# A change to a kernel

A Trainium2 kernel in raw Bass. Each change is traced through the code before it is run; then its result is given, and at the end why.

## The inputs

From the reference program:

~~~python
kernel_name = 'mk_adj_ffn_d2_adj_256_98c791'
~~~

The reference program's inputs, by name, type and shape:

~~~text
x: float32 [64, 256, 256]
adj: float32 [64, 256, 256]
nodemask: float32 [64, 256]
L0_gnn_W: float32 [256, 256]
L0_gnn_b: float32 [256]
L0_ffn_sW1: float32 [256, 256]
L0_ffn_sb1: float32 [256]
L0_ffn_sW2: float32 [256, 128]
L0_ffn_sb2: float32 [128]
L0_ffn_sW3: float32 [128, 256]
L0_ffn_sb3: float32 [256]
L0_ffn_eW1: float32 [4, 256, 128]
L0_ffn_eb1: float32 [4, 128]
L0_ffn_eW2: float32 [4, 128, 64]
L0_ffn_eb2: float32 [4, 64]
L0_ffn_eW3: float32 [4, 64, 256]
L0_ffn_eb3: float32 [4, 256]
L0_ffn_gW: float32 [256, 4]
L0_ffn_gb: float32 [4]
L1_gnn_W: float32 [256, 256]
L1_gnn_b: float32 [256]
L1_ffn_router_w: float32 [8, 256]
L1_ffn_w1: float32 [8, 256, 256]
L1_ffn_b1: float32 [8, 256]
L1_ffn_w2: float32 [8, 256, 256]
L1_ffn_b2: float32 [8, 256]
~~~

## The kernel

This version passes the check below. Parts that the changes do not touch are left out, as marked.

~~~python
from contextlib import ExitStack
import numpy as np
import concourse.bass as bass
from concourse import mybir
fp32 = mybir.dt.float32
f32r = mybir.dt.float32r
bf16 = mybir.dt.bfloat16
i32 = mybir.dt.int32
ALU = mybir.AluOpType
ACT = mybir.ActivationFunctionType
AX = mybir.AxisListType
P = 128
GRAPHS, N, D = 64, 256, 256
TOK = GRAPHS * N
T = 4
PT = T * P
PAIRS = GRAPHS // 2
RING = 4
KD = D // P
E0, E1 = 4, 8
# ... lines 21 to 25 left out
NJ = TOK // P + E1
TILES = 2 * NJ
# ... lines 28 to 54 left out
JOBS = [
    ("xT0k0", 0), ("xT0k1", 1), ("ATg0", 0), ("ATg1", 1), ("T0g0", 0), ("T0g1", 1), ("M0g0", 0), ("M0g1", 1),
    ("xT1k0", 2), ("xT1k1", 3), ("GL", 7), ("S1m0", 2), ("S1m1", 3), ("S2", 7), ("E1e0", 2), ("E1e1", 3),
    ("E1e2", 2), ("EP0", 7), ("E1e3", 3), ("CBT", 7), ("EP1", 7), ("G0", 2), ("G1", 3), ("O1g0", 7), ("O1g1", 2),
# ... lines 59 to 61 left out
SPLIT = {j for j, _ in JOBS if j[:2] in ("xT", "AT", "T0", "T1", "S1", "S2", "E1") and not j.startswith("xT3")}
BANK, USE, HI_USE, USES, HI_USES = {}, {}, {}, [0] * 8, [0] * 8
for _j, _b in JOBS:
    USES[_b] += 1
    BANK[_j], USE[_j] = _b, USES[_b]
# ... lines 67 to 73 left out
    W0[_n] = (_at, _c)
    _at += _c
W0_COLS = _at
# ... lines 77 to 85 stand in the diff
            return ctx.enter_context(nc.semaphore(name))
        def keep(name, shape, dt=fp32, stack=ctx):
            return stack.enter_context(nc.sbuf_tensor(name, shape, dt))
        cst = keep("cst", [P, C_ALL])
        ones_r = keep("ones_r", [P, PT], f32r)
# ... lines 91 to 100 left out
        gb = keep("gb", [P, E0])
        gWp = keep("gWp", [P, KD, 2 * E0], f32r)
        base = keep("base", [P, R])
# ... lines 104 to 109 stand in the diff
        cnt_i = keep("cnt_i", [P, 3 * R], i32)
        cnt_f = keep("cnt_f", [P, 4 * R])
        pay = [keep(f"pay_{s}", [P, T, ROW]) for s in range(2)]
        idx = [keep(f"idx_{s}", [P, 2, T], i32) for s in range(2)]
        stage_stack = ExitStack()
        stage = keep("stage", [P, W0_COLS], fp32, stage_stack)
        bstage = keep("bstage", [P, B0_COLS], fp32, stage_stack)
        btmp = keep("btmp", [P, B0_COLS], f32r, stage_stack)
        ostage = keep("ostage", [16, D], fp32, stage_stack)
# ... lines 119 to 127 stand in the diff
            return keep(name, shape, dt, A)
        xnY = ka("xnY", [P, T, D])
        xThY, xTlY = ka("xThY", [P, KD, PT], f32r), ka("xTlY", [P, KD, PT], f32r)
# ... lines 131 to 151 stand in the diff
        rs = {q: ka("rs" + q, [P, 16]) for q in "0123"}
        deg, dz, nz = ka("deg", [P, T]), ka("dz", [P, T]), ka("nz", [P, T])
        dsc = [ka(f"dsc_{s}", [P, 3, T]) for s in range(RING)]
        ch = {n: ka("ch_" + n, [P, 2 * T, E1]) for n in ("lg", "key", "ex", "pr", "r1", "oh1", "r2", "oh2", "msk", "w", "c")}
        cs = {n: ka("cs_" + n, [P, 2 * T]) for n in ("m", "s", "rs", "a", "b", "m2", "s2", "rs2")}
# ... lines 157 to 162 stand in the diff
        tab_f = keep("tab_f", [P, 2 * TILES], fp32, C)
        packs_i = keep("packs_i", [P, TILES // PACK], i32, C)
        packs_f = keep("packs_f", [P, TILES // PACK], fp32, C)
# ... lines 166 to 172 stand in the diff
        HALF_UNIT = NJ // UT
        isel = [kc(f"isel_{u}", [P, UT, 2], i32) for u in range(U)]
        g = [kc(f"g_{u}", [P, UT, ROW]) for u in range(U)]
        gTh = [kc(f"gTh_{v}", [P, UT * D], f32r) for v in range(V2)]
        gTl = [kc(f"gTl_{v}", [P, UT * D], f32r) for v in range(V2)]
        hf = [kc(f"hf_{v}", [P, UT * D]) for v in range(V2)]
        hTh = [kc(f"hTh_{v}", [P, UT * D], f32r) for v in range(V2)]
        hTl = [kc(f"hTl_{v}", [P, UT * D], f32r) for v in range(V2)]
        ysb = [kc(f"ysb_{u}", [P, UT, D]) for u in range(U)]
        w1l = kc("w1l", [P, E1 * WC], f32r)
        mstage = w1l[:, :].bitcast(fp32)
        w1h = kc("w1h", [P, E1 * WC], f32r)
        scratch = [kc(n, [P, NJ, E1]) for n in ("ends_before", "jumps")]
        C.close()
        ps = [ctx.enter_context(nc.psum_tensor(f"bank{b}", [P, 512], fp32)) for b in range(8)]
        bank_full = [sem(f"bank_full{b}") for b in range(8)]
        hi_done = [sem(f"hi_done{b}") for b in range(8)]
        bank_free = [sem(f"bank_free{b}") for b in range(8)]
        w_loaded, w_hi, w_ready = sem("w_loaded"), sem("w_hi"), sem("w_ready")
        mb_kept = sem("mb_kept")
        bias_loaded, o_copied = sem("bias_loaded"), sem("o_copied")
        misc = sem("setup_steps")
        x_loaded, adj_loaded = [sem(f"x_loaded{s}") for s in range(RING)], [sem(f"adj_loaded{s}") for s in range(2)]
        deg_ready = sem("deg_ready")
        var_ready = {q: sem("var_ready" + q) for q in "0123"}
        rstd_ready = {q: sem("rstd_ready" + q) for q in "0123"}
        xn_ready = {q: sem("xn_ready" + q) for q in "0123"}
        nb_steps = sem("power_steps")
        scale_ready = sem("scale_ready")
        x1_ready, x3_ready = sem("x1_ready"), sem("x3_ready")
        shift_ready, exp_ready, diff_ready, exp2_ready, cb_ready = (sem(s) for s in ("shift_ready", "exp_ready", "diff_ready", "exp2_ready", "cb_ready"))
        gated, gh_ready = sem("gated"), sem("gh_ready")
        mask_ready, idx_ready = sem("mask_ready"), sem("idx_ready")
        choice_steps, dz_ready = sem("choice_steps"), sem("dz_ready")
        pow_ready = {q: sem("pow_ready" + q) for q in "0123"}
        st_ready, mv_ready = {q: sem("st_ready" + q) for q in "0123"}, {q: sem("mv_ready" + q) for q in "0123"}
        scattered = [sem(f"scattered{s}") for s in range(2)]
# ... lines 210 to 216 stand in the diff
        rows_full, gT_hi, gT_lo = sem("rows_full"), sem("gT_hi"), sem("gT_lo")
        hid_full, hf_ready = sem("hid_full"), sem("hf_ready")
# ... lines 219 to 225 stand in the diff
            turn, a_turn, first = n
            return first * per + k if a_turn == 0 else turn * (a_turn * per) + (first * per + k)
        def ago(n, d):
            return n[0], n[1], n[2] - d
        def slot(n, ring=RING):
            return n[2] % ring
        def rows_of(n, per, count):
            return bass.ds(val(n, per, 0), count)
        def w0(half, name, lo, cols):
            c0, _ = W0[name]
            return (w0h, w0l)[half][:, c0 + lo:c0 + lo + cols]
# ... lines 237 to 240 left out
        def loaded(engine, table, first, count, most):
            return nc.values_load_multi_w_load_instructions(table[0:1, bass.ds(first, count)], engines=(engine,), min_val=0, max_val=most)[1]
        STEPS = PAIRS + RING - 1
        FIRST = RING
        TURNS = (PAIRS - 1 - FIRST) // RING
# ... lines 246 to 289 left out
        def _(sp):
# ... lines 291 to 293 left out
            kp = lambda ap: ap.rearrange("(k p) n -> p k n", p=P)
            k2 = lambda ap, k: ap.rearrange("p (k n) -> p k n", k=k)
            sp.dma_start(k2(col("g0"), KD), kp(a["g0W"])).then_inc(w_loaded, 16)
            sp.dma_start(k2(col("g1"), KD), kp(a["g1W"])).then_inc(w_loaded, 16)
            sp.dma_start(k2(col("sW1"), KD), kp(a["sW1"])).then_inc(w_loaded, 16)
            sp.dma_start(k2(col("sW2"), KD), kp(a["sW2"])).then_inc(w_loaded, 16)
            sp.dma_start(col("sW3"), a["sW3"]).then_inc(w_loaded, 16)
            sp.dma_start(k2(col("eW3"), 2), a["eW3"].rearrange("(b e) g o -> (e g) b o", b=2)).then_inc(w_loaded, 16)
            sp.dma_start(k2(col("gW"), KD), kp(a["gW"])).then_inc(w_loaded, 16)
            for e in range(E0):
                sp.dma_start(k2(col("eW1")[:, e * D:(e + 1) * D], KD), kp(a["eW1"][e])).then_inc(w_loaded, 16)
# ... lines 305 to 308 left out
            sp.dma_start(rW[:, :, :], kp(a["rW"])).then_inc(w_loaded, 16)
            def load(n):
                rows = rows_of(n, PT, PT)
                sp.dma_start(x[slot(n)][:, :, :], a["x"][rows, :].rearrange("(t p) f -> p t f", p=P)).then_inc(x_loaded[slot(n)], 16)
            def load_adj(n):
                rows = rows_of(n, PT, PT)
                sp.dma_start(adj[slot(n, 2)][:, :, :], a["adj"][rows, :].rearrange("(t p) f -> p t f", p=P)).then_inc(adj_loaded[slot(n, 2)], 16)
# ... lines 316 to 319 left out
                for e in range(E1):
                    sp.dma_start(routed[r][E1 * CAP + e * P:E1 * CAP + (e + 1) * P, :], fillers).then_inc(padded, 16)
            sp.wait_ge(mb_steps, 1)
# ... lines 323 to 339 stand in the diff
                        hold(sp)
                        sp.wait_ge(deg_ready, val(ago(k, 1), 1, 1))
                        hold(sp)
# ... lines 343 to 350 left out
            def fill_up(r):
                for row in loaded(mybir.EngineType.SP, cnt_i, r * E1, E1, E1 * CAP):
                    sp.dma_start(routed[r][bass.ds(row, P), :], fillers).then_inc(padded, 16)
            fill_up(0)
            sp.wait_ge(scattered[0], (PAIRS // 2 + 1) * 2 * T * 16)
            sp.wait_ge(scattered[1], PAIRS // 2 * 2 * T * 16)
# ... lines 357 to 365 stand in the diff
                hold(sp)
                for i, row in enumerate(loaded(mybir.EngineType.SP, tab_i, t * (LONG * UT) + u * UT, UT, E1 * CAP + (E1 - 1) * P)):
                    sp.dma_start(g[u % U][:, i, :], routed[r][bass.ds(row, P), :]).then_inc(g_loaded[u % U], 16)
# ... lines 369 to 378 left out
        def _(act):
            def freed(job, n, ins):
                ins.then_inc(bank_free[BANK[job]], 1)
            def full(job, n):
                act.wait_ge(bank_full[BANK[job]], val(n, USES[BANK[job]], USE[job]))
            def high(job, n, dst, func=ACT.Copy):
                full(job, n)
                nc.scalar.activation(dst, ps[BANK[job]][:, :], func).then_inc(hi_done[BANK[job]], 1)
# ... lines 387 to 392 left out
            def expert_out(i, n):
                job = f"EP{i}"
                full(job, n)
                nc.scalar.activation(ef[:, i, :], ps[BANK[job]][:, :], ACT.Relu, bias=eb2[:, i:i + 1]).then_inc(bank_free[BANK[job]], 1)
            def conv_out(job, n, dst, gph, d):
                full(job, n)
                for i in range(2):
                    t = 2 * gph + i
                    ins = nc.scalar.activation(dst[:, t, :], ps[BANK[job]][:, i * D:(i + 1) * D], ACT.Relu, scale=d[:, t:t + 1])
                ins.then_inc(bank_free[BANK[job]], 1)
            def norm(n, q, src, dst):
                act.wait_ge(rstd_ready[q], val(n, 1, 1))
                for t in range(T):
                    ins = nc.scalar.activation(dst[:, t, 0:D], src[:, t, :], ACT.Identity, scale=rs[q][:, t:t + 1], bias=rs[q][:, 12 + t:13 + t])
                ins.then_inc(xn_ready[q], 1)
            def degrees(n):
                act.wait_ge(adj_loaded[slot(n, 2)], adj_value(n))
                for t in range(T):
                    ins = nc.scalar.activation(junk[:, t, :], adj[slot(n, 2)][:, t, :], ACT.Copy, accum_out=deg[:, t:t + 1])
                ins.then_inc(deg_ready, 1)
            def lead_rows(n):
                for i in range(KD):
                    high(f"xT0k{i}", n, xThA[:, i, :])
            def lead_adj(n):
                for q in range(2):
                    high(f"ATg{q}", n, ATh[slot(n)][:, q, :, :].rearrange("p a b -> p (a b)"))
            def router_in(n, i):
                job = f"xT3k{i}"
# ... lines 421 to 429 stand in the diff
                A, B, C_, D_ = active(a), active(b), active(c), active(d)
                last = k[1] == 0 and k[2] == STEPS - 1
                if k[1] == 0 and k[2] == 0:
                    act.wait_ge(x_loaded[0], 16)
                    norm(a, "0", x[0], xnA)
                    lead_rows(a)
                    lead_adj(a)
                if A:
                    act.wait_ge(scale_ready, val(a, 1, 1))
                    high_scaled("T0g0", a, ThA, 0, dsc[slot(a)][:, 0, :])
# ... lines 440 to 442 left out
                if D_:
                    router_in(d, 0)
                if A:
# ... lines 446 to 451 stand in the diff
                    norm(c, "2", x[slot(c)], xnY)
# ... lines 453 to 466 stand in the diff
                if C_:
                    for i in range(KD):
                        high(f"xT2k{i}", c, xThY[:, i, :])
                if B:
                    for i in range(2):
                        high(f"E1e{i}", b, hh[:, 2 + i, :], ACT.Relu)
                    high("S2", b, s2h[:, :], ACT.Relu)
                if B or D_:
# ... lines 475 to 481 stand in the diff
                        high_scaled(f"T1g{q}", c, ThY, q, dsc[slot(c)][:, 1, :])
                if B:
                    high("E1e2", b, hh[:, 0, :], ACT.Relu)
                    expert_out(0, b)
                    high("E1e3", b, hh[:, 1, :], ACT.Relu)
                if starts(k):
                    norm(nxt, "0", x[slot(nxt)], xnA)
                if B:
                    full("CBT", b)
                    nc.scalar.activation(cbT[0:16, :], ps[BANK["CBT"]][0:16, :], ACT.Copy).then_inc(bank_free[BANK["CBT"]], 1)
# ... lines 492 to 497 stand in the diff
                        act.wait_ge(gated, val(b, 2, i + 1))
                        nc.scalar.activation(gh[:, i, :], ps[BANK[f"G{i}"]][:, :], ACT.Copy).then_inc(gh_ready, 1)
                if starts(k):
# ... lines 501 to 508 left out
            rows = bass.ds(0, PT)
            act.dma_start(adj[0][:, :, :], a["adj"][rows, :].rearrange("(t p) f -> p t f", p=P)).then_inc(adj_loaded[0], 16)
            act.dma_start(x[0][:, :, :], a["x"][rows, :].rearrange("(t p) f -> p t f", p=P)).then_inc(x_loaded[0], 16)
            act.wait_ge(w_ready, 2)
            for row in (0, LOW_ROW):
                for name, src in (("g0", a["g0b"]), ("g1", a["g1b"]), ("sb1", a["sb1"]), ("eb1", a["eb1"]), ("sb2", a["sb2"])):
                    flat = src if len(src.shape) == 1 else src.rearrange("e n -> (e n)")
                    n = flat.shape[0]
                    act.dma_start(bstage[row:row + 1, B0[name]:B0[name] + n], flat.rearrange("(a n) -> a n", a=1)).then_inc(bias_loaded, 16)
            for r0 in (0, 4, 8):
                act.dma_start(ostage[r0:r0 + 4, :], a["eb3"]).then_inc(bias_loaded, 16)
            for r0 in (12, 13):
                act.dma_start(ostage[r0:r0 + 1, :], a["sb3"].rearrange("(a n) -> a n", a=1)).then_inc(bias_loaded, 16)
# ... lines 522 to 529 stand in the diff
                cols = slice(i * W0_COLS // 4, (i + 1) * W0_COLS // 4)
                nc.scalar.activation(w0h[:, cols], stage[:, cols], ACT.Copy).then_inc(w_hi, 1)
            act.wait_ge(mb_kept, 2 * 16)
            over_steps(act, step)
# ... lines 534 to 540 stand in the diff
                nc.scalar.activation(hf[v][:, :], ps[2 + v][:, :], ACT.Gelu).then_inc(hf_ready, 1)
            def hidden_high(t, u, later):
                n, v = unit_of(t, u, later), (u + later) % V2
                act.wait_ge(hidT_full, n + 1)
                nc.scalar.activation(hTh[v][:, :], ps[4 + v][:, :], ACT.Copy).then_inc(hT_hi, 1)
            def weighted(t, u, r):
                n, v, q = unit_of(t, u), u % V2, u % U
                act.wait_ge(out_full, n + 1)
                for i in range(UT):
                    half = ps[6 + v][:, i * D:(i + 1) * D]
                    if r == 0:
                        ins = nc.scalar.activation(half, half, ACT.Identity, scale=g[q][:, i, D:D + 1], bias=g[q][:, i, D + 4:D + 5])
                    else:
                        if i == 0:
                            act.wait_ge(returned[q], slot_rows(t, u))
                        ins = nc.scalar.activation(ysb[q][:, i, :], half, ACT.Copy, scale=g[q][:, i, D + 1:D + 2])
# ... lines 557 to 571 left out
        def _(dve):
            V = nc.vector
            def low(job, n, dst, hi, op=None):
# ... lines 575 to 580 left out
                ins.then_inc(bank_free[BANK[job]], 1)
            def low_scaled(job, n, dst, hi, gph, d):
# ... lines 583 to 587 left out
                ins.then_inc(bank_free[BANK[job]], 1)
            def stats(n, q, src):
# ... lines 590 to 599 left out
                V.tensor_scalar(vp[q][:, 0:T], mv[q][:, :, 1], LN_EPS, None, ALU.add).then_inc(var_ready[q], 1)
            def degree_factors(n):
# ... lines 602 to 606 left out
                V.tensor_scalar(vp["0"][:, 8:12], deg[:, :], 1.0, DEG_EPS, ALU.add, ALU.add).then_inc(var_ready["0"], 1)
            def scales(n):
# ... lines 609 to 612 left out
                V.tensor_tensor(dsc[s][:, 2, :], rs["0"][:, 8:12], mask_cols[:, rows_of(n, T, T)], ALU.mult).then_inc(scale_ready, 1)
            CHOICE_STEPS = 37
            def choices(b, d, B, D_):
# ... lines 616 to 624 left out
                if B:
                    job = "GL"
                    dve.wait_ge(bank_full[BANK[job]], val(b, USES[BANK[job]], USE[job]))
# ... lines 628 to 630 left out
                    V.tensor_tensor(ch["lg"][:, 0:T, 0:E0], ch["lg"][:, 0:T, 0:E0], gates[:, :, E0:2 * E0], ALU.add).then_inc(bank_free[BANK[job]], 1)
                    dve.wait_ge(bank_free[BANK[job]], val(b, USES[BANK[job]], USE[job] + 1))
# ... lines 633 to 635 left out
                if D_:
                    job = "RL"
                    dve.wait_ge(bank_full[BANK[job]], val(d, USES[BANK[job]], USE[job]))
                    V.tensor_copy(ch["lg"][:, T:2 * T, :], ps[BANK[job]][:, 0:T * E1].rearrange("p (t e) -> p t e", t=T))\
                        .then_inc(bank_free[BANK[job]], 1)
                    dve.wait_ge(bank_free[BANK[job]], val(d, USES[BANK[job]], USE[job] + 1))
# ... lines 642 to 697 left out
                if B:
# ... lines 699 to 702 left out
                    V.tensor_tensor(cb[:, :, 8:12], ch["c"][:, 0:T, 0:E0], cb[:, :, 0:4].bitcast(fp32), ALU.subtract).then_inc(cb_ready, 1)
# ... lines 704 to 707 left out
                if D_:
# ... lines 709 to 720 left out
                    dve.wait_ge(bank_full[BANK[job]], val(d, USES[BANK[job]], USE[job]))
# ... lines 722 to 724 left out
                    after(V.tensor_tensor(rt["q1"][:, :, :], rt["pos"][:, :, 0:E1], ch["oh1"][:, T:2 * T, :], ALU.mult))
                    after(V.tensor_tensor(rt["q2"][:, :, :], rt["pos"][:, :, E1:R], ch["oh2"][:, T:2 * T, :], ALU.mult))
                    V.tensor_tensor(base[:, :], ps[BANK[job]][:, T * R:(T + 1) * R], base[:, :], ALU.add).then_inc(bank_free[BANK[job]], 1)
                    after(V.tensor_scalar(tok[:, :], tok[:, :], float(PT), None, ALU.add))
                    after(V.tensor_scalar(pay[s][:, :, D + 3:D + 4], pay[s][:, :, D + 3:D + 4], 1.0, None, ALU.add))
# ... lines 730 to 739 left out
            def lead_rows(n):
                for i in range(KD):
                    low(f"xT0k{i}", n, xTlA[:, i, :], xThA[:, i, :].bitcast(fp32))
            def lead_adj(n):
# ... lines 744 to 760 stand in the diff
                    lead_rows(a)
                    lead_adj(a)
                if A:
                    low_scaled("T0g0", a, TlA, ThA, 0, dsc[slot(a)][:, 0, :])
# ... lines 765 to 769 left out
                if A:
                    low_scaled("T0g1", a, TlA, ThA, 1, dsc[slot(a)][:, 0, :])
                if B:
                    for m in range(2):
                        low(f"S1m{m}", b, hl[:, m, :], hh[:, m, :].bitcast(fp32), ALU.max)
# ... lines 775 to 808 left out
                if B:
                    for i in range(2):
                        job = f"G{i}"
                        dve.wait_ge(bank_full[BANK[job]], val(b, USES[BANK[job]], USE[job]))
                        dve.wait_ge(bank_free[BANK[f"EP{i}"]], val(b, USES[BANK[f"EP{i}"]], USE[f"EP{i}"] + 1))
                        V.tensor_tensor(ps[BANK[job]][:, :], ps[BANK[job]][:, :], ef[:, i, :], ALU.mult).then_inc(gated, 1)
                    for i in range(2):
                        job = f"G{i}"
                        dve.wait_ge(gh_ready, val(b, 2, i + 1))
                        V.tensor_tensor(gl[:, i, :], ps[BANK[job]][:, :], gh[:, i, :].bitcast(fp32), ALU.subtract).then_inc(bank_free[BANK[job]], 1)
# ... lines 819 to 825 left out
                if B:
                    for q in range(2):
                        job = f"O1g{q}"
                        dve.wait_ge(bank_full[BANK[job]], val(b, USES[BANK[job]], USE[job]))
                        half = x[slot(b)][:, 2 * q:2 * q + 2, :].rearrange("p a b -> p (a b)")
                        V.tensor_tensor(half, half, ps[BANK[job]][:, :], ALU.add).then_inc(bank_free[BANK[job]], 1)
                    for q in range(2):
                        dve.wait_ge(bank_free[BANK[f"O1g{q}"]], val(b, USES[BANK[f"O1g{q}"]], USE[f"O1g{q}"] + 1))
# ... lines 834 to 838 left out
            V.memset(ch["lg"][:, :, :], KEY_FLOOR)
            V.memset(ch["pr"][:, :, :], 0.0)
            V.memset(cbT[:, :].bitcast(fp32), 0.0)
# ... lines 842 to 847 stand in the diff
            V.memset(ones_r[:, :].bitcast(fp32), 1.0).then_inc(dve_setup, 1)
            dve.wait_ge(dve_setup, 2)
            dve.wait_ge(misc, 16)
# ... lines 851 to 856 left out
            V.tensor_copy(mask_cols[:, :], ps[0][:, 0:P]).then_inc(dve_setup, 1)
            dve.wait_ge(dve_setup, 3)
            for b in range(8):
                V.sem_inc(bank_free[b], 1)
            first = (None, 0, 0)
            dve.wait_ge(x_loaded[0], 16)
# ... lines 863 to 869 stand in the diff
            dve.wait_ge(dve_setup, 5)
            V.tensor_tensor(mb_lo[:, :], mb_stage[:, :], mb_hi[:, :].bitcast(fp32), ALU.subtract).then_inc(mb_steps, 1)
            V.tensor_copy(btmp[LOW_ROW:LOW_ROW + 1, :], brow[LOW_ROW:LOW_ROW + 1, :].bitcast(fp32)).then_inc(dve_setup, 1)
            V.tensor_tensor(olo[:, :], ostage[:, :], ohi[:, :].bitcast(fp32), ALU.subtract).then_inc(dve_setup, 1)
            dve.wait_ge(dve_setup, 7)
            V.tensor_tensor(brow[LOW_ROW:LOW_ROW + 1, :], bstage[LOW_ROW:LOW_ROW + 1, :], btmp[LOW_ROW:LOW_ROW + 1, :].bitcast(fp32), ALU.subtract)
            V.tensor_scalar(otmp[:, :], ohi[:, :].bitcast(fp32), cst[0:16, C_MH:C_MH + 1], None, ALU.mult)
            V.memset(o_bias[:, :].bitcast(fp32), 0.0).then_inc(dve_setup, 1)
            dve.wait_ge(dve_setup, 8)
            V.scalar_tensor_tensor(out=o_bias[0:16, :], in0=olo[:, :].bitcast(fp32), scalar=cst[0:16, C_ML:C_ML + 1], in1=otmp[:, :],
                                   op0=ALU.mult, op1=ALU.add)
            for i in range(4):
                dve.wait_ge(w_hi, i + 1)
                cols = slice(i * W0_COLS // 4, (i + 1) * W0_COLS // 4)
                V.tensor_tensor(w0l[:, cols], stage[:, cols], w0h[:, cols].bitcast(fp32), ALU.subtract).then_inc(w_ready, 1)
# ... lines 885 to 889 left out
            dve.wait_ge(idx_ready, PAIRS)
# ... lines 891 to 905 left out
            for e in range(1, E1):
                b_step(V.tensor_tensor(rows_to[:, :, e:e + 1], rows_to[:, :, e:e + 1], rows_to[:, :, e - 1:e], ALU.add))
            b_step(V.tensor_scalar(cnt_f[:, 3 * R:4 * R], cnt_f[:, R:2 * R], -1.0, float(CAP), ALU.mult, ALU.add))
            jump = cnt_f[:, 3 * R:4 * R].rearrange("p (r e) -> p r e", r=2)
            def make_table(r):
# ... lines 911 to 913 left out
                b_step(V.tensor_tensor(jumps[:, :, :], ends_before[:, :, :], jump[:, r, :].unsqueeze(1).to_broadcast([P, NJ, E1]), ALU.mult))
                firsts, experts = (tab_f[:, h * TILES + r * NJ:h * TILES + (r + 1) * NJ] for h in range(2))
                b_step(V.reduce_sum(firsts, jumps[:, :, :], axis=AX.X))
                b_step(V.reduce_sum(experts, ends_before[:, :, 0:E1 - 1], axis=AX.X))
                b_step(V.tensor_tensor(firsts, firsts, cst[:, C_J:C_J + NJ], ALU.add))
                eight = lambda ap: ap.rearrange("p (j i) -> p j i", i=PACK)
                mine = slice(r * NJ // PACK, (r + 1) * NJ // PACK)
                b_step(V.tensor_tensor(eight(experts), eight(experts), cst[:, C_POW:C_POW + PACK].unsqueeze(1).to_broadcast([P, NJ // PACK, PACK]), ALU.mult))
                b_step(V.reduce_sum(packs_f[:, mine], eight(experts), axis=AX.X))
# ... lines 923 to 936 stand in the diff
                V.tensor_tensor(hTl[v][:, :], ps[4 + v][:, :], hTh[v][:, :].bitcast(fp32), ALU.subtract).then_inc(hT_lo, 1)
            def finish(t, u, r):
                n = unit_of(t, u)
# ... lines 940 to 943 left out
                if r == 0:
                    for i in range(UT):
                        ins = V.scalar_tensor_tensor(out=ysb[q][:, i, :], in0=g[q][:, i, 0:D], scalar=g[q][:, i, D + 3:D + 4],
                                                     in1=ps[6 + u % V2][:, i * D:(i + 1) * D], op0=ALU.mult, op1=ALU.add)
# ... lines 948 to 966 left out
        def _(pool):
# ... lines 968 to 973 left out
            def power(n, q, cols):
                per = 2 if q == "0" else 1
                pool.wait_ge(var_ready[q], val(n, per, per))
                G.tensor_tensor(rs[q][:, 0:cols], vp[q][:, 0:cols], minus_half[:, 0:cols], ALU.pow).then_inc(pow_ready[q], 1)
                pool.wait_ge(pow_ready[q], val(n, 1, 1))
                G.tensor_tensor(rs[q][:, 12:16], vp[q][:, 12:16], rs[q][:, 0:T], ALU.mult).then_inc(rstd_ready[q], 1)
            def residual(n, name, add, ready):
                for q in range(2):
                    job = f"{name}g{q}"
                    pool.wait_ge(bank_free[BANK[job]], val(n, USES[BANK[job]], USE[job] + 1))
                    half = lambda b: b[:, 2 * q:2 * q + 2, :].rearrange("p a b -> p (a b)")
                    G.tensor_tensor(half(x[slot(n)]), half(x[slot(n)]), half(add), ALU.add).then_inc(ready, 1)
# ... lines 986 to 1019 left out
            def send_back(t, u, r):
# ... lines 1021 to 1023 left out
                for i in range(UT):
# ... lines 1025 to 1028 left out
                    else:
                        G.indirect_dma_start(out=out, out_offset=at, in_=ysb[q][:, i, :], in_offset=None,
                                             bounds_check=TOK - 1, oob_is_err=False, compute_op=ALU.add).then_inc(returned[q], 16)
# ... lines 1032 to 1037 left out
        def _(pe):
            mm, turn = nc.tensor.matmul, nc.tensor.transpose
            ident = cst[:, C_ID:C_ID + P]
            def free(job, n):
                pe.wait_ge(bank_free[BANK[job]], val(n, USES[BANK[job]], USE[job]))
            def read_out(job, n):
                pe.wait_ge(bank_free[BANK[job]], val(n, USES[BANK[job]], USE[job] + 1))
            def filled(job, ins):
                ins.then_inc(bank_full[BANK[job]], 1)
            def mm3(o, left, right, start, stop):
                mm(o, left[0], right[0], start=start, stop=False)
                mm(o, left[0], right[1], start=False, stop=False)
                return mm(o, left[1], right[0], start=False, stop=stop)
# ... lines 1051 to 1059 left out
            def linear(n, name, xt, h, l, w, bias, graphs=range(2)):
                if 0 in graphs:
                    read_out(f"{xt}k1", n)
                for q in graphs:
                    job = f"{name}g{q}"
                    free(job, n)
                    for i in range(2):
# ... lines 1067 to 1069 left out
                        for k in range(KD):
                            cols = slice(t * P, (t + 1) * P)
                            ins = mm3(o, (h[:, k, cols], l[:, k, cols]), W(w, k * D, D), False, k == KD - 1)
                    filled(job, ins)
            def conv(n, s, name, h, l, loops, graphs=range(2)):
                for q in graphs:
                    job = f"{name}g{q}"
                    free(job, n)
                    for i in range(2):
                        o = ps[BANK[job]][:, i * D:(i + 1) * D]
                        for jb in range(2):
                            cols = slice(i * P, (i + 1) * P)
# ... lines 1082 to 1087 left out
            def dense(n, job, weights, rights, bias):
# ... lines 1089 to 1092 left out
                for k, (w, x_) in enumerate(zip(weights, rights)):
                    ins = mm3(o, w, x_, bias is None and k == 0, k == len(weights) - 1)
# ... lines 1095 to 1102 left out
            H = [(hh[:, m, :], hl[:, m, :]) for m in range(4)]
            def lead_rows(n):
                pe.wait_ge(xn_ready["0"], val(n, 1, 1))
                transposes(n, "xT0", xnA)
            def lead_adj(n):
                pe.wait_ge(adj_loaded[slot(n, 2)], adj_value(n))
                for q in range(2):
                    job = f"ATg{q}"
                    free(job, n)
                    for jb in range(2):
# ... lines 1113 to 1118 stand in the diff
                if k[1] == 0 and k[2] == 0:
                    lead_rows(a)
                    lead_adj(a)
                if A:
                    linear(a, "T0", "xT0", xThA, xTlA, "g0", "g0", (0,))
# ... lines 1124 to 1126 left out
                if D_:
                    pe.wait_ge(xn_ready["3"], val(d, 1, 1))
                    transposes(d, "xT3", pay[slot(d, 2)], (0,))
                if A:
                    linear(a, "T0", "xT0", xThA, xTlA, "g0", "g0", (1,))
                if D_:
                    transposes(d, "xT3", pay[slot(d, 2)], (1,))
                if B:
# ... lines 1135 to 1138 left out
                    for t in range(T):
                        o = ps[BANK[job]][:, t * 2 * E0:(t + 1) * 2 * E0]
                        for i in range(KD):
                            cols = slice(t * P, (t + 1) * P)
# ... lines 1143 to 1170 left out
                if D_:
# ... lines 1172 to 1174 left out
                    bank = ps[BANK[job]]
                    mm(bank[:, 0:R], tri_b[:, :], mb[:, 0, :], start=True, stop=True)
                    mm(bank[:, R:(T + 1) * R], ones_b[:, :], mb[:, 0, :].unsqueeze(1).to_broadcast([P, T, R]), start=True, stop=False)
                    mm(bank[:, R:T * R], tri_b[:, :], mb[:, 1:T, :], start=False, stop=False)
                    for u in range(1, T):
                        ins = mm(bank[:, (u + 1) * R:(T + 1) * R], ones_b[:, :], mb[:, u, :].unsqueeze(1).to_broadcast([P, T - u, R]), start=False, stop=(u == T - 1))
# ... lines 1181 to 1183 left out
                if B:
                    job = "CBT"
                    pe.wait_ge(cb_ready, val(b, 1, 1))
                    free(job, b)
                    for t in range(T):
                        ins = turn(ps[BANK[job]][0:16, t * P:(t + 1) * P], cb[:, t, :].bitcast(fp32), ident)
# ... lines 1190 to 1195 stand in the diff
                    for i in range(2):
                        job = f"G{i}"
                        free(job, b)
                        filled(job, mm(ps[BANK[job]][:, :], sel_r[:, i * P:(i + 1) * P], cbT[:, :], start=True, stop=True))
# ... lines 1200 to 1203 left out
                if B:
                    for i in range(2):
                        if i == 1 and starts(k):
                            lead_adj(nxt)
                        parts = [(q, ps[BANK[f"O1g{q}"]][:, i * D:(i + 1) * D], slice((2 * q + i) * P, (2 * q + i + 1) * P)) for q in range(2)]
                        for q, o, cols in parts:
                            if i == 0:
                                free(f"O1g{q}", b)
                            mm(o, cbT[:, cols], o_bias[:, :], start=True, stop=False)
                            mm3(o, (s2h[:, cols], s2l[:, cols]), W("sW3", 0, D), False, False)
# ... lines 1214 to 1222 left out
            turn(ps[0][:, 0:P], mask_rows[:, :], ident).then_inc(mask_turned, 1)
# ... lines 1224 to 1226 left out
            def turned(bank, src, full):
                for i in range(UT):
                    for k in range(KD):
                        c0 = (i * KD + k) * P
                        ins = turn(ps[bank][:, c0:c0 + P], src(i, k), ident)
# ... lines 1232 to 1238 left out
            def product(bank, w, h, l, experts, full, between=None):
                kept = None
                for i, e in enumerate(experts):
# ... lines 1242 to 1252 stand in the diff
                tt, uu = in_turn(t, u, later)
                pe.wait_ge(g_loaded[uu % U], slot_rows(tt, uu))
                turned(uu % V2, lambda i, k: g[uu % U][:, i, k * P:(k + 1) * P], rows_full)
            def first_product(t, u, later, experts):
                v = (u + later) % V2
                pe.wait_ge(gT_lo, unit_of(t, u, later) + 1)
                product(2 + v, 0, gTh[v], gTl[v], experts, hid_full)
# ... lines 1260 to 1263 left out
            def second_product(t, u, experts, between=None):
# ... lines 1265 to 1267 left out
                kept = product(6 + v, 1, hTh[v], hTl[v], experts, out_full, between)
# ... lines 1269 to 1287 left out
            pe.wait_ge(m_loaded, 2 * 16)
# ... lines 1289 to 1314 left out
~~~

## The check

Each version is built for the chip and then run in the instruction-level simulator with its race detector on. The run must end, and the outputs must be finite and agree with the reference within bounds. A version can fail by a data race, a semaphore race, a deadlock, NaN or inf, wrong values, a read of memory that it has not written, or a refusal by the build. The simulator fills memory that was never written with NaN and refuses most reads of bytes that still belong to an earlier tile.

## Change 1, to the kernel above

~~~diff
--- before.py
+++ after.py
@@ -77,9 +77,10 @@
 B0 = {"g0": 0, "g1": D, "sb1": 2 * D, "eb1": 3 * D, "sb2": 3 * D + E0 * EH1}
 B0_COLS = 3 * D + E0 * EH1 + P
 LOW_ROW = 32
+LIFT = 1.0
 def build(nc, a, out):
     routed = [nc.dram_tensor(f"routed{r}", (E1 * CAP + E1 * P, ROW), fp32, kind="Internal").ap() for r in range(2)]
-    bias_parts = nc.dram_tensor("bias_parts", (2, 2 * E1, D), fp32, kind="Internal").ap()
+    bias_parts = nc.dram_tensor("bias_parts", (2, E1, D), fp32, kind="Internal").ap()
     ctx = ExitStack()
     with ctx:
         def sem(name):
@@ -104,6 +105,7 @@
         tok = keep("tok", [P, T])
         minus_half = keep("minus_half", [P, 16])
         warm = keep("warm", [P, 1])
+        minus_ones = keep("minus_ones", [P, P])
         mask_rows = keep("mask_rows", [P, P])
         mask_cols = keep("mask_cols", [P, P])
         idx_credit = keep("idx_credit", [P, 4 + 16])
@@ -119,9 +121,9 @@
         ohi = keep("ohi", [16, D], f32r, stage_stack)
         olo = keep("olo", [16, D], f32r, stage_stack)
         otmp = keep("otmp", [16, D], fp32, stage_stack)
-        mb_stage = keep("mb_stage", [2 * E1, D], fp32, stage_stack)
-        mb_hi = keep("mb_hi", [2 * E1, D], f32r, stage_stack)
-        mb_lo = keep("mb_lo", [2 * E1, D], f32r, stage_stack)
+        mb_stage = keep("mb_stage", [E1, D], fp32, stage_stack)
+        mb_hi = keep("mb_hi", [E1, D], f32r, stage_stack)
+        mb_lo = keep("mb_lo", [E1, D], f32r, stage_stack)
         stage_stack.close()
         A = ExitStack()
         def ka(name, shape, dt=fp32):
@@ -131,21 +133,6 @@
         ThY, TlY = ka("ThY", [P, T, D], f32r), ka("TlY", [P, T, D], f32r)
         xnB = ka("xnB", [P, T, D])
         xThB, xTlB = ka("xThB", [P, KD, PT], f32r), ka("xTlB", [P, KD, PT], f32r)
-        xT3, mixed = ka("xT3", [P, KD, PT]), ka("mixed", [P, T, D])
-        x = [ka(f"x_{s}", [P, T, D]) for s in range(RING)]
-        adj = [ka(f"adj_{s}", [P, T, N]) for s in range(2)]
-        ATh = [ka(f"ATh_{s}", [P, 2, 2, N], f32r) for s in range(RING)]
-        ATl = [ka(f"ATl_{s}", [P, 2, 2, N], f32r) for s in range(RING)]
-        junk = ka("junk", [P, T, N], bf16)
-        xnA = ka("xnA", [P, T, D])
-        xThA, xTlA = ka("xThA", [P, KD, PT], f32r), ka("xTlA", [P, KD, PT], f32r)
-        ThA, TlA = ka("ThA", [P, T, D], f32r), ka("TlA", [P, T, D], f32r)
-        hh, hl = ka("hh", [P, 4, PT], f32r), ka("hl", [P, 4, PT], f32r)
-        gh, gl = hh[:, 2:4, :], hl[:, 2:4, :]
-        s2h, s2l = ka("s2h", [P, PT], f32r), ka("s2l", [P, PT], f32r)
-        ef = ka("ef", [P, 2, PT])
-        cbT = ka("cbT", [P, PT], f32r)
-        cb = ka("cb", [P, T, 16], f32r)
         st = {q: ka("st" + q, [P, T, 6]) for q in "0123"}
         mv = {q: ka("mv" + q, [P, T, 2]) for q in "0123"}
         vp = {q: ka("vp" + q, [P, 16]) for q in "0123"}
@@ -157,6 +144,25 @@
         rt = {n: ka("rt_" + n, [P, T, c]) for n, c in (("pos", R), ("q1", E1), ("q2", E1))}
         mb = ka("mb", [P, T, R], bf16)
         idx_f = ka("idx_f", [P, 2, T])
+        xT3 = ka("xT3", [P, KD, PT])
+        x = [ka(f"x_{s}", [P, T, D]) for s in range(RING)]
+        ATh, ATl = [None] * RING, [None] * RING
+        def ring_slot(s):
+            ATh[s], ATl[s] = ka(f"ATh_{s}", [P, 2, 2, N], f32r), ka(f"ATl_{s}", [P, 2, 2, N], f32r)
+        ring_slot(RING - 1)
+        adj = [ka(f"adj_{s}", [P, T, N]) for s in range(2)]
+        junk = ka("junk", [P, T, N], bf16)
+        s2h, s2l = ka("s2h", [P, PT], f32r), ka("s2l", [P, PT], f32r)
+        ef = ka("ef", [P, 2, PT])
+        cbT = ka("cbT", [P, PT], f32r)
+        cb = ka("cb", [P, T, 16], f32r)
+        for s in range(RING - 1):
+            ring_slot(s)
+        xnA = ka("xnA", [P, T, D])
+        xThA, xTlA = ka("xThA", [P, KD, PT], f32r), ka("xTlA", [P, KD, PT], f32r)
+        ThA, TlA = ka("ThA", [P, T, D], f32r), ka("TlA", [P, T, D], f32r)
+        hh, hl = ka("hh", [P, 4, PT], f32r), ka("hl", [P, 4, PT], f32r)
+        gh, gl = hh[:, 2:4, :], hl[:, 2:4, :]
         A.close()
         C = ExitStack()
         tab_i = keep("tab_i", [P, 2 * TILES], i32, C)
@@ -166,7 +172,9 @@
         def kc(name, shape, dt=fp32):
             return keep(name, shape, dt, C)
         WC = 2 * KD * D
-        b1r = kc("b1r", [P, 2 * E1 * D], f32r)
+        HALF_W = E1 * KD * D
+        b2r = kc("b2r", [P, E1 * D], f32r)
+        b1_row = kc("b1_row", [P, E1 * D])
         U, UT, V2 = 8, 2, 2
         UNITS = TILES // UT
         LONG = 2 * U
@@ -210,7 +218,8 @@
         last_scattered = [sem(f"last_scattered{r}") for r in range(2)]
         counts_ready, padded, table_ready = sem("counts_ready"), sem("padded"), sem("table_ready")
         m_loaded, mw_hi, mw_ready = sem("m_loaded"), sem("mw_hi"), sem("mw_ready")
-        mw_loaded = [sem(f"mw_loaded{h}") for h in range(4)]
+        mw_loaded = [sem(f"mw_loaded{w}") for w in range(2)]
+        b1_loaded, mw_sum, mw_folded = sem("b1_loaded"), sem("mw_sum"), sem("mw_folded")
         slot_used = sem("slot_used")
         g_loaded = [sem(f"g_loaded{u}") for u in range(U)]
         returned = [sem(f"returned{u}") for u in range(U)]
@@ -219,7 +228,7 @@
         hidT_full, hT_hi, hT_lo = sem("hidT_full"), sem("hT_hi"), sem("hT_lo")
         out_full, y_scaled, y_ready, sel_ready = sem("out_full"), sem("y_scaled"), sem("y_ready"), sem("sel_ready")
         dve_setup, act_steps, a_done, b_steps, mb_steps = (sem(n) for n in ("dve_setup", "act_steps", "a_done", "b_steps", "mb_steps"))
-        b1_clear = sem("b1_clear")
+        b2_clear = sem("b2_clear")
         mask_turned, mask_loaded, held = sem("mask_turned"), sem("mask_loaded"), sem("held")
         block = ctx.enter_context(nc.Block())
         def val(n, per, k):
@@ -323,17 +332,21 @@
             for i, part in enumerate((mb_hi, mb_lo)):
                 sp.dma_start(bias_parts[i], part[:, :].bitcast(fp32)).then_inc(mb_kept, 16)
             def load_experts():
-                last, quarter = (None, 0, PAIRS - 1), E1 // 4
+                last = (None, 0, PAIRS - 1)
+                sp.wait_ge(bank_free[BANK["O1g1"]], val(last, USES[BANK["O1g1"]], USE["O1g1"] + 1))
+                for w, name in enumerate(("w1", "w2")):
+                    halves = mstage[:, w * HALF_W:(w + 1) * HALF_W].rearrange("p (e k n) -> p e k n", e=E1, k=KD)
+                    for e in range(E1):
+                        sp.dma_start(halves[:, e, :, :], kp(a[name][e])).then_inc(mw_loaded[w], 16)
+            def load_first_biases():
+                last = (None, 0, PAIRS - 1)
                 sp.wait_ge(bank_free[BANK["M1g1"]], val(last, USES[BANK["M1g1"]], USE["M1g1"] + 1))
-                for h in range(4):
-                    experts = mstage[:, h * quarter * WC:(h + 1) * quarter * WC].rearrange("p (e w k n) -> p e w k n", e=quarter, w=2, k=KD)
-                    for w, name in enumerate(("w1", "w2")):
-                        for e in range(quarter):
-                            sp.dma_start(experts[:, e, w, :, :], kp(a[name][h * quarter + e])).then_inc(mw_loaded[h], 16)
+                sp.dma_start(b1_row[0:1, :], a["b1"].rearrange("(a e) n -> a (e n)", a=1)).then_inc(b1_loaded, 16)
             def step(k):
                 d, nxt = ago(k, 3), ago(k, -1)
-                if k[1] == 0 and k[2] == STEPS - 1:
+                if k[1] == 0 and k[2] == STEPS - 2:
                     load_experts()
+                    load_first_biases()
                 if starts(k):
                     if k[1] != 0 or k[2] >= 1:
                         sp.wait_ge(bank_full[BANK["ATg1"]], val(ago(k, 1), USES[BANK["ATg1"]], USE["ATg1"]))
@@ -357,9 +370,9 @@
             sp.wait_ge(last_scattered[0], T * 16)
             sp.sem_inc(a_done, 1)
             sp.wait_ge(mb_kept, 2 * 16)
-            sp.wait_ge(b1_clear, 1)
+            sp.wait_ge(b2_clear, 1)
             for i, row in enumerate((0, 1)):
-                sp.dma_start(b1r[row:row + 1, :].bitcast(fp32), bias_parts[i].rearrange("(a e) n -> a (e n)", a=1)).then_inc(m_loaded, 16)
+                sp.dma_start(b2r[row:row + 1, :].bitcast(fp32), bias_parts[i].rearrange("(a e) n -> a (e n)", a=1)).then_inc(m_loaded, 16)
             sp.wait_ge(padded, (R + E1) * 16)
             def load_unit(t, u, r):
                 sp.wait_ge(slot_used, t * LONG + (u + 1))
@@ -421,9 +434,12 @@
                 full(job, n)
                 nc.scalar.activation(xT3[:, i, :], ps[BANK[job]][:, :], ACT.Copy).then_inc(bank_free[BANK[job]], 1)
             def weights_high(h):
-                quarter = E1 // 4
-                act.wait_ge(mw_loaded[h], 16 * 2 * quarter)
-                cols = slice(h * quarter * WC, (h + 1) * quarter * WC)
+                if h < 2:
+                    act.wait_ge(mw_loaded[1], 16 * E1)
+                    cols = slice(HALF_W + h * HALF_W // 2, HALF_W + (h + 1) * HALF_W // 2)
+                else:
+                    act.wait_ge(mw_folded, 2 * (h - 1))
+                    cols = slice((h - 2) * HALF_W // 2, (h - 1) * HALF_W // 2)
                 nc.scalar.activation(w1h[:, cols], mstage[:, cols], ACT.Copy).then_inc(mw_hi, 1)
             def step(k):
                 a, b, c, d, nxt = k, ago(k, 1), ago(k, 2), ago(k, 3), ago(k, -1)
@@ -446,6 +462,8 @@
                     high_scaled("T0g1", a, ThA, 1, dsc[slot(a)][:, 0, :])
                 if D_:
                     router_in(d, 1)
+                if last:
+                    weights_high(2)
                 if starts(k):
                     degrees(nxt)
                 if C_:
@@ -453,14 +471,11 @@
                 if B:
                     for m in range(2):
                         high(f"S1m{m}", b, hh[:, m, :], ACT.Relu)
-                if last:
-                    weights_high(0)
-                    weights_high(1)
                 if B or D_:
                     act.wait_ge(shift_ready, val(b, 1, 1))
                     nc.scalar.activation(ch["ex"][:, :, :], ch["key"][:, :, :], ACT.Exp).then_inc(exp_ready, 1)
                 if last:
-                    weights_high(2)
+                    weights_high(3)
                 if A:
                     for q in range(2):
                         conv_out(f"M0g{q}", a, xnA, q, dsc[slot(a)][:, 0, :])
@@ -475,7 +490,6 @@
                     act.wait_ge(diff_ready, val(b, 1, 1))
                     nc.scalar.activation(ch["pr"][:, 0:T, :], ch["w"][:, 0:T, :], ACT.Exp).then_inc(exp2_ready, 1)
                 if last:
-                    weights_high(3)
                     nc.scalar.activation(warm[:, :], minus_half[:, 0:1], ACT.Gelu)
                 if C_:
                     for q in range(2):
@@ -492,6 +506,9 @@
                 if C_:
                     for q in range(2):
                         conv_out(f"M1g{q}", c, xnY, q, dsc[slot(c)][:, 2, :])
+                    if k[1] == 0 and k[2] == STEPS - 2:
+                        weights_high(0)
+                        weights_high(1)
                 if B:
                     expert_out(1, b)
                     for i in range(2):
@@ -522,8 +539,7 @@
             for b in range(2):
                 act.dma_start(eb2[:, b:b + 1], a["eb2"].rearrange("e (g a) -> (e g) a", a=1)[b * P:(b + 1) * P, :]).then_inc(bias_loaded, 16)
             act.dma_start(gb[:, :], a["gb"].rearrange("(a n) -> a n", a=1).to_broadcast([P, E0])).then_inc(bias_loaded, 16)
-            for w, name in enumerate(("b1", "b2")):
-                act.dma_start(mb_stage[w * E1:(w + 1) * E1, :], a[name]).then_inc(bias_loaded, 16)
+            act.dma_start(mb_stage[:, :], a["b2"]).then_inc(bias_loaded, 16)
             degrees((None, 0, 0))
             act.wait_ge(w_loaded, 16 * 16)
             for i in range(4):
@@ -534,7 +550,7 @@
             def rows_high(t, u, later):
                 n, v = unit_of(t, u, later), (u + later) % V2
                 act.wait_ge(rows_full, n + 1)
-                nc.scalar.activation(gTh[v][:, :], ps[v][:, :], ACT.Copy).then_inc(gT_hi, 1)
+                nc.scalar.activation(gTh[v][:, :], ps[v][:, :], ACT.Copy, bias=LIFT).then_inc(gT_hi, 1)
             def gelu(t, u, later):
                 n, v = unit_of(t, u, later), (u + later) % V2
                 act.wait_ge(hid_full, n + 1)
@@ -744,17 +760,25 @@
                 flat = lambda t, q: t[slot(n)][:, q, :, :].rearrange("p a b -> p (a b)")
                 for q in range(2):
                     low(f"ATg{q}", n, flat(ATl, q), flat(ATh, q).bitcast(fp32))
+            def weights_folded(h):
+                dve.wait_ge(mw_sum, h + 1)
+                two = mstage[:, h * HALF_W // 4:(h + 1) * HALF_W // 4].rearrange("p (e k n) -> p e k n", e=2, k=KD)
+                sums = ps[h][:, :].rearrange("p (e n) -> p e n", e=2)
+                for k in range(KD):
+                    ins = V.scalar_tensor_tensor(out=two[:, :, k, :], in0=sums, scalar=1.0 / (LIFT * D), in1=two[:, :, k, :], op0=ALU.mult, op1=ALU.add)
+                ins.then_inc(mw_folded, 1)
             def weights_low(h):
-                quarter = E1 * WC // 4
                 dve.wait_ge(mw_hi, h + 1)
-                cols = slice(h * quarter, (h + 1) * quarter)
+                lo = HALF_W + h * HALF_W // 2 if h < 2 else (h - 2) * HALF_W // 2
+                cols = slice(lo, lo + HALF_W // 2)
                 V.tensor_tensor(w1l[:, cols], mstage[:, cols], w1h[:, cols].bitcast(fp32), ALU.subtract).then_inc(mw_ready, 1)
             def step(k):
                 a, b, c, d, nxt = k, ago(k, 1), ago(k, 2), ago(k, 3), ago(k, -1)
                 A, B, C_, D_ = active(a), active(b), active(c), active(d)
                 if k[1] == 0 and k[2] == STEPS - 1:
-                    V.memset(b1r[:, :].bitcast(fp32), 0.0).then_inc(b1_clear, 1)
-                    weights_low(0)
+                    for h in range(4):
+                        weights_folded(h)
+                    V.memset(b2r[:, :].bitcast(fp32), 0.0).then_inc(b2_clear, 1)
                 chain = choices(b, d, B, D_) if B or D_ else iter(())
                 go = lambda: next(chain, None)
                 if k[1] == 0 and k[2] == 0:
@@ -842,6 +866,7 @@
             V.memset(ones_b[:, :], 1.0)
             V.memset(cb[:, :, :].bitcast(fp32), 0.0)
             V.memset(btmp[:, :].bitcast(fp32), 0.0)
+            V.memset(minus_ones[:, :], -1.0)
             V.memset(otmp[:, :], 1.0).then_inc(dve_setup, 1)
             dve.wait_ge(dve_setup, 1)
             V.memset(cb[:, :, 12:14].bitcast(fp32), 1.0)
@@ -863,7 +888,7 @@
             stats(first, "0", x[0])
             degree_factors(first)
             scales(first)
-            dve.wait_ge(bias_loaded, 16 * 20)
+            dve.wait_ge(bias_loaded, 16 * 19)
             V.tensor_copy(brow[:, :], bstage[:, :]).then_inc(dve_setup, 1)
             V.tensor_copy(ohi[:, :], ostage[:, :])
             V.tensor_copy(mb_hi[:, :], mb_stage[:, :]).then_inc(dve_setup, 1)
@@ -923,14 +948,15 @@
                 V.tensor_copy(packs_i[:, mine], packs_f[:, mine])
                 V.tensor_copy(tab_i[:, r * NJ:(r + 1) * NJ], firsts).then_inc(table_ready, 1)
             make_table(0)
-            for h in range(1, 4):
-                weights_low(h)
             V.sem_inc(slot_used, U)
             V.sem_inc(y_ready, V2)
+            for h in range(4):
+                weights_low(h)
             def rows_low(t, u, later):
                 n, v = unit_of(t, u, later), (u + later) % V2
                 dve.wait_ge(gT_hi, n + 1)
-                V.tensor_tensor(gTl[v][:, :], ps[v][:, :], gTh[v][:, :].bitcast(fp32), ALU.subtract).then_inc(gT_lo, 1)
+                V.scalar_tensor_tensor(out=gTl[v][:, :], in0=ps[v][:, :], scalar=LIFT, in1=gTh[v][:, :].bitcast(fp32), op0=ALU.add, op1=ALU.subtract)\
+                    .then_inc(gT_lo, 1)
             def hidden_low(t, u, later):
                 n, v = unit_of(t, u, later), (u + later) % V2
                 dve.wait_ge(hT_hi, n + 1)
@@ -1113,6 +1139,16 @@
                         for i in range(2):
                             ins = turn(ps[BANK[job]][:, jb * N + i * P:jb * N + (i + 1) * P], adj[slot(n, 2)][:, 2 * q + i, jb * P:(jb + 1) * P], ident)
                     filled(job, ins)
+            def expert_sums():
+                pe.wait_ge(b1_loaded, 16)
+                pe.wait_ge(mw_loaded[0], 16 * E1)
+                for h in range(4):
+                    pe.wait_ge(bank_free[h], USES[h] * PAIRS + 1)
+                    two = mstage[:, h * HALF_W // 4:(h + 1) * HALF_W // 4].rearrange("p (e k n) -> p e k n", e=2, k=KD)
+                    mm(ps[h][:, :], ones_r[0:1, 0:P].bitcast(fp32), b1_row[0:1, h * 2 * D:(h + 1) * 2 * D], start=True, stop=False)
+                    for k in range(KD):
+                        ins = mm(ps[h][:, :], minus_ones[:, :], two[:, :, k, :], start=False, stop=k == KD - 1)
+                    ins.then_inc(mw_sum, 1)
             def step(k):
                 a, b, c, d, nxt = k, ago(k, 1), ago(k, 2), ago(k, 3), ago(k, -1)
                 A, B, C_, D_ = active(a), active(b), active(c), active(d)
@@ -1190,6 +1226,8 @@
                     filled(job, ins)
                 if C_:
                     conv(c, slot(c), "M1", ThY, TlY, True, (1,))
+                if k[1] == 0 and k[2] == STEPS - 2:
+                    expert_sums()
                 if B:
                     experts_mid(b, 1)
                     read_out("CBT", b)
@@ -1242,11 +1280,12 @@
                     if i and between:
                         kept = between()
                     o = ps[bank][:, i * D:(i + 1) * D]
-                    mm(o, ones_r[:, 0:P], b1r[:, bass.ds(e * D + w * E1 * D, D)], start=True, stop=False)
+                    if w == 1:
+                        mm(o, ones_r[:, 0:P], b2r[:, bass.ds(e * D, D)], start=True, stop=False)
                     for k in range(KD):
                         cols = slice((i * KD + k) * P, (i * KD + k + 1) * P)
-                        c = bass.ds(e * WC + (w * KD + k) * D, D)
-                        ins = mm3(o, (h[:, cols], l[:, cols]), (w1h[:, c], w1l[:, c]), False, k == KD - 1)
+                        c = bass.ds(e * (KD * D) + (w * E1 * KD + k) * D, D)
+                        ins = mm3(o, (h[:, cols], l[:, cols]), (w1h[:, c], w1l[:, c]), w == 0 and k == 0, k == KD - 1)
                 ins.then_inc(full, 1)
                 return kept
             def rows_turned(t, u, later):
~~~

### Trace

1. Hunks in order.
- `LIFT` is added. `bias_parts` shrinks to (2, E1, D).
- `minus_ones` is added: 512 bytes per partition, kept.
- `mb_stage`, `mb_hi` and `mb_lo` go from 16 to 8 partitions.
- Region A is reordered and `mixed` is removed.
- `b1r` becomes `b2r` plus `b1_row`, and weights are laid out w1 half then w2 half.
- Semaphores `mw_loaded[2]`, `b1_loaded`, `mw_sum`, `mw_folded`, `b2_clear`.
- SP loads experts at STEPS-2, plus the b1 row.
- ACT: new `weights_high` halves and places; `bias=LIFT`; one bias DMA fewer.
- DVE: `weights_folded`, `weights_low` moved, count 19, lifted `rows_low`.
- PE: `expert_sums` on banks 0 to 3, and `product` without a first bias.

2. Algebra. `expert_sums` leaves b1 - colsum(W1) in bank h for experts 2h and 2h+1. The fold adds that over 256 to every row of W1. Then (x+1)W1' = xW1 + b1 + sum(x)·c. The gathered rows come from norm "3", so sum(x) is about 0 and the result is xW1 + b1. Indices: HALF_W = 8·2·256 = 4096, and each h takes 1024 columns, two experts. `product` reads e·512 + (w·16+k)·256, which is 4096 + e·512 + k·256 for w = 1. These agree.

3. Operands. The fold has one PSUM input and one SBUF input. `rows_low` has the same mix. The matmul output of 512 fp32 is one bank. `start=True` on the b1 matmul clears the bank for all four quadrants, and later matmuls add. In `product`, w = 0 starts at k = 0, and w = 1 starts at the bias. The second half's start clears bits only after the first half is complete.

4. Counts. `bias_loaded`: 2·5 + 3 + 2 + 2 + 1 + 1 = 19, matching `16 * 19`. `mw_loaded[w]` receives 8·16 = 128, matching `16 * E1`. `mw_folded` reaches 2 before `weights_high(2)` and 4 before `weights_high(3)`.

5. Is there a deadlock at step 33 (STEPS = 35)? Pair 31 is c and pair 30 is d. PE waits `bank_free[h] >= USES[h] * PAIRS + 1` for h = 0..3, so no pair-31 d job may use those banks. The printed jobs there belong to a and b, with the last on bank 2 being O1g1, freed in step 32. The c and d jobs are in left-out lines. SP waits M1g1 of pair 31, which PE issued before `expert_sums` and ACT drains before `weights_high(0)`. No cycle shows.

6. Does the early load hit live bytes? Offsets are from the common start of A and C. In A, xnY through xTlB take 32768 bytes, then the small buffers about 5008, xT3 to 41872, x to 58256, and slot 3 of AT to 66448. Next come adj to about 74640, junk, s2, ef, cbT and cb to about 87184, and AT slots 0 to 2 to about 111760. In C, with ROW near 264, w1l starts near 74900 and ends near 107660. The SP wait on O1g1 of pair 31 follows PE's M1 of pair 30 in step 32 (slot 2) and the reads of s2 and cbT. TensorE matmuls complete in program order, as the Trainium skill's TensorE page states, so those reads are finished. Slot 3 and x lie below. `b1_row` (about 12816 to 21008) covers ThY and TlY, last read by M1g1, whose free is awaited, and the start of xnB, whose last read by PE comes before that M1g1. This closes.

7. Is bank 0 reused in the routed phase before DVE's fold has read it? PE waits `m_loaded`, which follows `b2_clear`, placed on DVE after all four folds. Closed.

8. Does the reordering of A move something under the staging tensors? They share the start with A through `stage_stack.close()`. Sizes per partition: `stage` is W0_COLS·4, bstage and btmp are 1408·4 = 5632 each (EH1 = 128, from `eb1` and the 256-column `eW1` blocks). ostage, ohi, olo and otmp are 4096 together, and the three mb tensors 3072 together. Fewer partitions do not shrink the free bytes. The sum beside `stage` is 18432.

9. W0_COLS is built in left-out lines, but the loads give widths: g0 512, g1 512, sW1 512, sW2 256, sW3 256, eW3 512, gW at least 8, eW1 1024. That is at least 3592 columns. The wait `16 * 16` against 12 printed loads leaves four, which fits one eW2 load per expert, 64 columns each by `eb2`'s (e g) layout: 3848 columns, 15392 bytes. Staging then ends at 33824: mb_stage 30752 to 31776, mb_hi to 32800, mb_lo to 33824.

10. In the old A, 32768 onward was xT3 and `mixed`, with x_0 only at 40960, so staging touched nothing live. Now `st` starts at 32768: st to 33152, mv to 33280, vp to 33536, rs from 33536 (rs0 to 33600), deg from 33792. mb_lo covers rs0 on partitions 0 to 7.

11. Is rs0 live then? DVE runs `stats(first, "0", x[0])`, `degree_factors(first)` and `scales(first)`, and Pool fills rs0 with the rstd and bias of pair 0. Only after that does DVE execute `V.tensor_copy(mb_hi...)` and `V.tensor_tensor(mb_lo[:, :], ...).then_inc(mb_steps, 1)`. ACT reads rs0 in step 0 through `norm(a, "0", x[0], xnA)`, after `act.wait_ge(mb_kept, 2 * 16)`. Nothing printed recomputes rs0 for pair 0 between them. So scale and bias on partitions 0 to 7 are low parts of b2, tiny finite numbers. If eW2 took 512 columns, mb_hi would cover rs0 instead and mb_lo would reach dsc and ch; the damage would be similar.

12. Does an order defect come before it? ACT's read is ordered after mb_lo's write by `mb_steps`, the DMA and `mb_kept`. Pool's last rs0 write against DVE's mb_lo write depends on the wait inside `scales`, which is left out. Later DVE stats follow PE and ACT work behind `mb_kept`.

13. Space: A loses 4096, C keeps its size because 8192 + 8192 replaces 16384, and the kept part gains 512. It fits.

14. Weighing. The fold, counts and tail overlaps hold on the printed lines. The fault is the small buffers moved to 32768, under mb_hi and mb_lo. It would be deterministic: 32 tokens of pair 0 get a nearly zero normalization and the graph convolution spreads the error, unless the simulator refuses the read of `rs0`. A race report on the same bytes is second. The uncertainty is the left-out width of W0. The forecast is wrong values.

Verdict before the run: it gives wrong values (chance of passing: 30 in 100).

### Result

The version failed with a data race.

~~~text
RaceCondition: Single-core race (core 0)
WRITE(mb_stage) without proper synchronization with prior op READ(st0) which is DVE instruction #25, but this WRITE is only synchronized with DVE instructions through #3. The current op is SDMA packets on HWDGE queue of Activation (qActDynamicHW) engines 0,1,2,3,4,5,6,7 (#20 on engine 0).
Prior Instruction I-4625 : DVE BNStatsAggregate out=[dt.float32@mv0_set:[[8, 128], [1, 2]]] in=[dt.float32@st0_set:[[24, 128], [1, 6]]] 
Current Instruction I-2527 : ACT DMACopy out=[dt.float32@mb_stage_set:[[256, 8], [1, 256]]] in=[dt.float32@in_b2_set:[[256, 8], [1, 256]]] queue=qActDynamicHW mode=Copy oob_is_err=True cce_op=AluOpType.bypass single_packet=False ant_dge_precooked=True  update:S[bias_loaded]+=16
~~~

## Trying a fix

Steps 10 and 14 found this overlap. The message's `WRITE(mb_stage)` against DVE's `READ(st0)` shows the staging reaching farther, as in step 11's alternative width. One repair is to give 32768 upward a late-written tenant: `xT3`, which clears `mb_hi` and `mb_lo` too and leaves `x` in place.

~~~diff
--- before.py
+++ after.py
@@ -134,4 +134,5 @@
         xnB = ka("xnB", [P, T, D])
         xThB, xTlB = ka("xThB", [P, KD, PT], f32r), ka("xTlB", [P, KD, PT], f32r)
+        xT3 = ka("xT3", [P, KD, PT])
         st = {q: ka("st" + q, [P, T, 6]) for q in "0123"}
         mv = {q: ka("mv" + q, [P, T, 2]) for q in "0123"}
@@ -145,5 +146,4 @@
         mb = ka("mb", [P, T, R], bf16)
         idx_f = ka("idx_f", [P, 2, T])
-        xT3 = ka("xT3", [P, KD, PT])
         x = [ka(f"x_{s}", [P, T, D]) for s in range(RING)]
         ATh, ATl = [None] * RING, [None] * RING
~~~

`mb_stage` meets `st0`, so it starts below 32864 and the three staging tensors end below 35936. The small buffers now start at 36864, and `xT3` is first written in a later step. The sum before `x` is unchanged. The small buffers now lie under late `g` and `gTh`, written after the scatters. The main risk is a hidden fault in the early expert load or in the bank waits at STEPS - 2, which rest on left-out jobs. Chance of passing: 77 in 100.

The patched version passed the check.

The run confirms that no race or wrong value remains in the simulator; the patched version was not run on a chip. The patch cures the fault by moving `xT3` alone: it adds no wait, gives up no part of the change and keeps the region's size. "as in step 11's alternative width" rests on the left-out W0 table, and "late `g` and `gTh`" on the left-out `ROW`; both are likely, not shown. Steps 10 and 14 had named the region, but not the overlap of `mb_stage` with `st0` that the message reports; they named `mb_lo` over `rs0`, and `mb_hi` with `mb_lo`.

## Why change 1 failed

When two names cover the same bytes and one use is a write, the two uses need an order; here, between a DMA and DVE, that takes a semaphore. ACT issues the b2 load after `act.wait_ge(w_ready, 2)`, and no printed wait orders it after `stats(first, "0", x[0])`.

If W0 is 4104 columns (likely, its table is left out), `mb_stage` spans 16416 + 11264 + 4096 = 31776 to 32800, which puts 32 bytes into the statistics buffer on partitions 0 to 7.

In the first kernel `xT3` and `mixed` stood at 32768. ACT first writes `xT3` in step work, after `mb_kept`, and that protected these lines.

A chip would be exposed too: the Trainium skill's architecture page calls unsynchronized access to the same memory a real hazard. If b2 lands between the statistics and their aggregation, eight partitions can aggregate wrong values, in the first token tile and, since 32 bytes reach past its 24, in the second (not run).

The trace in hindsight. Step 9 took eW2 as "64 columns each" from the `eb2` layout, which does not fix the stored width. That put `mb_stage` at 30752 to 31776, clear of the statistics buffers, and the message contradicts it. Step 10's claim that `mb_lo` covers `rs0` rests on the same width. Step 11 raised 512 columns but followed only `mb_hi` and `mb_lo`, and called the damage "similar". With 512, 3592 + 512 = 4104 columns carries the tail of `mb_stage` past 32768.

Step 12 asked "Does an order defect come before it?" only for `mb_lo`. The writer of `mb_stage` is a DMA on another queue, and the printed ACT lines before it show no wait for the DVE statistics.

The overwrite that step 11 named is likely a second hazard. At that width `mb_hi`, at 32800 to 33824, covers `rs0`, and `mb_lo` reaches `dsc_0` before step 0 reads them (not run). Step 14 found the right region, but named the wrong tensors as the fault and put the race report second. The patched version has neither overlap, since `xT3` covers that range.

To carry over. When a change reorders tensors in a region that overlays start-up staging, recompute every staging tensor's span against the new neighbours. For each overlap, check the order of the early writers, DMAs first, against the early readers and the other writers of those bytes, for every width the left-out sizes allow.
